# A change to a kernel

A Trainium2 kernel in raw Bass. Each change is traced through the code before it is run; then its result is given, and at the end why.

## The inputs

From the reference program:

~~~python
kernel_name = 'mk_seq_postln_d1_jaxref_r8_d5901f'
_drawn_inputs = setup_inputs
def setup_inputs(seed: int=0):
    np.random.seed(seed)
    _w = jnp.asarray
    def _L0_attn_setup():
        import jax, jax.numpy as jnp
        import numpy as np
        import math
        B, T, C = (2, 256, 256)
        NH, L = (16, 128)
        key = jax.random.key(seed)
        ks = jax.random.split(key, 7)
        s = 0.02
        return {'x': jax.random.normal(ks[0], (B, T, C), dtype=jnp.float32), 'W_lat': jax.random.normal(ks[1], (C, L), dtype=jnp.float32) * s, 'b_lat': jnp.zeros((L,), dtype=jnp.float32), 'W_d': jax.random.normal(ks[2], (C, NH * L), dtype=jnp.float32) * s, 'b_d': jnp.zeros((NH * L,), dtype=jnp.float32), 'W_proj': jax.random.normal(ks[3], (NH * L, C), dtype=jnp.float32) * s, 'b_proj': jnp.zeros((C,), dtype=jnp.float32)}
    _L0_attn_in = _L0_attn_setup()
    def _L0_ffn_setup():
        import jax, jax.numpy as jnp
        import numpy as np
        B, S, D, DFF = (4, 512, 256, 1024)
        CAPACITY_FACTOR = 0.5
        K = int(CAPACITY_FACTOR * S)
        key = jax.random.key(seed)
        ks = jax.random.split(key, 5)
        hidden_states = jax.random.normal(ks[0], (B, S, D), dtype=jnp.float32)
        router_weight = jax.random.normal(ks[1], (D,), dtype=jnp.float32) * 0.02
        router_bias = jnp.zeros((1,), dtype=jnp.float32)
        w1 = jax.random.normal(ks[2], (D, DFF), dtype=jnp.float32) * (1.0 / np.sqrt(D))
        b1 = jnp.zeros((DFF,), dtype=jnp.float32)
        w2 = jax.random.normal(ks[3], (DFF, D), dtype=jnp.float32) * (1.0 / np.sqrt(DFF))
        b2 = jnp.zeros((D,), dtype=jnp.float32)
        return {'hidden_states': hidden_states, 'router_weight': router_weight, 'router_bias': router_bias, 'w1': w1, 'b1': b1, 'w2': w2, 'b2': b2}
    _L0_ffn_in = _L0_ffn_setup()
    _d = {'L0_attn_x': _L0_attn_in['x'], 'L0_attn_W_lat': _L0_attn_in['W_lat'], 'L0_attn_b_lat': _L0_attn_in['b_lat'], 'L0_attn_W_d': _L0_attn_in['W_d'], 'L0_attn_b_d': _L0_attn_in['b_d'], 'L0_attn_W_proj': _L0_attn_in['W_proj'], 'L0_attn_b_proj': _L0_attn_in['b_proj'], 'L0_ffn_router_weight': _L0_ffn_in['router_weight'], 'L0_ffn_router_bias': _L0_ffn_in['router_bias'], 'L0_ffn_w1': _L0_ffn_in['w1'], 'L0_ffn_b1': _L0_ffn_in['b1'], 'L0_ffn_w2': _L0_ffn_in['w2'], 'L0_ffn_b2': _L0_ffn_in['b2']}
    _x0 = _d['L0_attn_x']
    _d['L0_attn_x'] = jax.random.normal(jax.random.fold_in(jax.random.key(seed), 1), (2, 512, 256), dtype=_x0.dtype)
    del _x0
    return _d
def setup_inputs(seed=0):
    import zlib
    import numpy as np
    out = dict(_drawn_inputs(seed))
    spreads = {'L0_attn_b_lat': (0.0, 0.1),
     'L0_attn_b_d': (0.0, 2.0),
     'L0_attn_b_proj': (0.0, 0.1),
     'L0_ffn_b1': (0.0, 0.596),
     'L0_ffn_b2': (0.0, 0.411)}
    factors = {'L0_attn_W_d': 6.639}
    for name, (base, spread) in spreads.items():
        noise = np.random.default_rng([zlib.crc32(name.encode()), seed]).standard_normal(out[name].shape)
        drawn = base * np.exp(spread * noise) if base else spread * noise
        out[name] = jnp.asarray(drawn.astype(out[name].dtype))
    for name, factor in factors.items():
        out[name] = (out[name] * factor).astype(out[name].dtype)
    return out
~~~

## The kernel

This version passes the check below. Parts that the changes do not touch are left out, as marked.

~~~python
import math
from contextlib import ExitStack
import concourse.bass as bass
from concourse import mybir
F32 = mybir.dt.float32
F32R = mybir.dt.float32r
BF16 = mybir.dt.bfloat16
ACT = mybir.ActivationFunctionType
ALU = mybir.AluOpType
P = 128
BATCH, SEQ, DIM = 2, 512, 256
HEADS, LAT = 16, 128
FFN = 1024
KEEP = SEQ // 2
TILES = SEQ // P
CH = DIM // P
FCH = FFN // P
RCH = KEEP // P
UNITS = BATCH * HEADS
SCALE = 1.0 / math.sqrt(LAT)
EPS = 1e-5
# ... lines 22 to 29 stand in the diff
        def sb(name, shape, dt=F32, stack=top):
            return stack.enter_context(nc.sbuf_tensor(name, shape, dt))
        def sem(name):
            return top.enter_context(nc.semaphore(name))
        x1 = sb("x1", [P, BATCH * TILES, DIM])
        W2_AT = CH * FFN
        WF_COLS = W2_AT + FCH * DIM
        wf_raw = sb("wf_raw", [P, WF_COLS])
        wf_hi, wf_lo = (sb(n, [P, WF_COLS], F32R) for n in ("wf_hi", "wf_lo"))
        still = sb("still", [P, SEQ], BF16)
        ident = sb("ident", [P, P])
        ones_bf = sb("ones_bf", [P, 1], BF16)
        mask_row = sb("mask_row", [P, SEQ])
        earlier = sb("earlier", [P, P], BF16)
        iota_row = sb("iota_row", [P, KEEP])
        iota_col = sb("iota_col", [P, RCH])
        B_LAT, B_ONE, BIASES = HEADS, HEADS + 1, HEADS + 1 + FCH
        bias_rows = sb("bias_rows", [BIASES, P])
        bias_cols = sb("bias_cols", [P, BIASES])
        bproj_all = sb("bproj_all", [P, DIM])
        b2_all = sb("b2_all", [P, DIM])
        rw_all = sb("rw_all", [P, DIM])
        rb_all = sb("rb_all", [P, 1])
        zero = sb("zero", [P, 512])
        minus_half = sb("minus_half", [P, TILES])
        negmax = sb("negmax", [P, 2, TILES])
        sums = sb("sums", [P, 2, TILES])
        rinv = sb("rinv", [P, 2, TILES])
# ... lines 58 to 65 left out
        score_row = sb("score_row", [P, SEQ])
        beats = sb("beats", [P, TILES, SEQ], BF16)
        ties = sb("ties", [P, TILES, P], BF16)
        rank_row = sb("rank_row", [P, SEQ])
# ... lines 70 to 77 left out
        selT = sb("selT", [P, BATCH, RCH, SEQ], F32R)
        bank = [top.enter_context(nc.psum_tensor(f"bank{i}", [P, 512], F32)) for i in range(6)]
        ps_s3, ps_s2, ps_s10, ps_t0, ps_t1, ps_y = bank
        ps_q = ps_s3
        ps_out = top.enter_context(nc.psum_tensor("ps_out", [P, TILES, DIM], F32))
        def sems(name):
            return [sem(f"{name}{b}") for b in range(BATCH)]
        x_in = [[sem(f"x_in{b}_{half}") for half in range(2)] for b in range(BATCH)]
# ... lines 86 to 103 left out
        scores_ready, negmax_done, exp_done, rinv_done = (
            sem(n) for n in ("scores_ready", "negmax_done", "exp_done", "rinv_done"))
        norm_act, norm_dve = sem("norm_act"), sem("norm_dve")
        pt_ready, pt_last_done, pt_hi_done, pt_lo_done = (
            sem(n) for n in ("pt_ready", "pt_last_done", "pt_hi_done", "pt_lo_done"))
        y_ready, y_hi_done, y_lo_done = sem("y_ready"), sem("y_hi_done"), sem("y_lo_done")
# ... lines 110 to 126 left out
        def wait(eng, s, value):
            if not isinstance(value, int) or value > 0:
                eng.wait_ge(s, value)
# ... lines 130 to 133 left out
        xT_hi = [sb(f"xT_hi{b}", [P, CH, SEQ], F32R, att) for b in range(BATCH)]
        xT_lo = [sb(f"xT_lo{b}", [P, CH, SEQ], F32R, att) for b in range(BATCH)]
        kT = [sb(f"kT{b}", [P, SEQ], F32, att) for b in range(BATCH)]
        kT_hi = [sb(f"kT_hi{b}", [P, SEQ], F32R, att) for b in range(BATCH)]
        kT_lo = [sb(f"kT_lo{b}", [P, SEQ], F32R, att) for b in range(BATCH)]
        k_hi = [sb(f"k_hi{b}", [P, TILES - 1, LAT], F32R, att) for b in range(BATCH)]
        k_lo = [sb(f"k_lo{b}", [P, TILES - 1, LAT], F32R, att) for b in range(BATCH)]
        k_last = [sb(f"k_last{b}", [P, LAT], F32, att) for b in range(BATCH)]
        wd_raw = [sb(f"wd_raw{s}", [P, CH, LAT], F32, att) for s in range(2)]
        wd_hi = [sb(f"wd_hi{s}", [P, CH, LAT], F32R, att) for s in range(2)]
        wd_lo = [sb(f"wd_lo{s}", [P, CH, LAT], F32R, att) for s in range(2)]
        wp_raw = [sb(f"wp_raw{s}", [P, DIM], F32, att) for s in range(2)]
        wp_hi = [sb(f"wp_hi{s}", [P, DIM], F32R, att) for s in range(2)]
        wp_lo = [sb(f"wp_lo{s}", [P, DIM], F32R, att) for s in range(2)]
        qT_first = [sb(f"qT_first{s}", [P, P], F32, att) for s in range(2)]
        qT_hi = [sb(f"qT_hi{s}", [P, SEQ], F32R, att) for s in range(2)]
        qT_lo = [sb(f"qT_lo{s}", [P, SEQ], F32R, att) for s in range(2)]
        yT_hi, yT_lo = sb("yT_hi", [P, SEQ], F32R, att), sb("yT_lo", [P, SEQ], F32R, att)
        probs = [sb(f"probs{s}", [P, P_COLS], F32, att) for s in range(2)]
        pT_last = sb("pT_last", [P, P], F32, att)
        pT_hi, pT_lo = sb("pT_hi", [P, PT_COLS], F32R, att), sb("pT_lo", [P, PT_COLS], F32R, att)
        att.close()
        xs_hi = sb("xs_hi", [P, BATCH, CH, KEEP], F32R)
        xs_lo = sb("xs_lo", [P, BATCH, CH, KEEP], F32R)
        hid = sb("hid", [P, FCH, KEEP])
        gelu_first = sb("gelu_first", [P, 1])
        hid_hi = sb("hid_hi", [P, BATCH, FCH, KEEP], F32R)
        hid_lo = sb("hid_lo", [P, BATCH, FCH, KEEP], F32R)
        net_hi = sb("net_hi", [P, BATCH, RCH, DIM], F32R)
        net_lo = sb("net_lo", [P, BATCH, RCH, DIM], F32R)
# ... lines 164 to 172 stand in the diff
            def live(self, k):
                return 0 <= self.fixed + k < UNITS
            def batch(self, k):
                return (self.fixed + k) // HEADS
            def place(self, k):
                return (self.fixed + k) % 2
            def use(self, k):
                return self.turn + (self.fixed + k) // 2
            def head(self, k):
                return self.p + (k - self.batch(k) * HEADS)
        LOOPS = [(3, 5)]
        LAST = UNITS + 2
        def periods(eng, body):
            p = -1
            for first, times in LOOPS + [(LAST, 0)]:
                for q in range(p, first):
                    body(Period(q, q, 0))
                if times:
                    with eng.Fori(0, times) as i:
                        for q in range(first, first + 2):
                            body(Period(i * 2 + q, q, i))
                p = first + 2 * times
        WAKING, AWAKE = 6, 3
        CONSTS = 6
        AT_OUT = HEADS + 1
        (AT_STATS, AT_VARIANCE, AT_APPLY, AT_SCORE, AT_TURN, AT_COMPARE, AT_COMPARE_2, AT_RANK,
         AT_SELECT, AT_SELECT_T) = range(AT_OUT + 1, AT_OUT + 11)
        WF_PERIODS = range(13, 29)
# ... lines 201 to 203 left out
        hidden_banks = [ps_s10, ps_s3, ps_s2, ps_y]
# ... lines 205 to 208 left out
        def scatter_bank(b, j):
            if b:
                return (ps_t0, ps_t1, ps_s2, ps_s3)[j][:, 0:DIM]
            return (ps_t0, ps_t1)[j // 2][:, (j % 2) * DIM:(j % 2 + 1) * DIM]
# ... lines 213 to 218 left out
        def _(sp):
            wd = W_d.rearrange("(c p) n -> p c n", p=P)
            def load_wd(unit, place, head):
                wait(sp, wd_split, unit - 1)
                sp.dma_start(wd_raw[place][:], wd[:, :, bass.ds(head * LAT, LAT)]).then_inc(wd_in[place], 16)
            def load_wp(unit, place, head):
                wait(sp, wp_split, unit - 1)
                sp.dma_start(wp_raw[place][:], W_proj[bass.ds(head * LAT, LAT), :]).then_inc(wp_in[place], 16)
# ... lines 227 to 239 left out
            for dst, src in ((bproj_all, b_proj), (b2_all, b2), (rw_all, router_w), (rb_all, router_b)):
                n = src.shape[0]
                sp.dma_start(dst[:], src.rearrange("(a n) -> a n", a=1).broadcast_to([P, n])).then_inc(rows_in, 16)
            def period(at):
                if at.live(3) and at.fixed >= -1:
                    load_wd(at.p + 3, at.place(3), at.head(3))
                if at.live(0) and at.fixed >= 1:
                    load_wp(at.p, at.place(0), at.head(0))
# ... lines 248 to 254 left out
            for b, j0, j1 in STORES:
                sp.wait_ge(ln_done[b], TILES + j1)
                sp.dma_start(out[b, j0 * P:j1 * P].rearrange("(j p) d -> p j d", p=P),
                             x1[:, b * TILES + j0:b * TILES + j1, :]).then_inc(stored[b], 16)
# ... lines 259 to 261 left out
        def _(pe):
            def product(dst, left, right, first=True, last=True, check=False):
                (lh, ll), (rh, rl) = left, right
                pe.matmul(dst, lh, rh, start=first, stop=False, skip_group_check=check)
                pe.matmul(dst, lh, rl, start=False, stop=False, skip_group_check=check)
                return pe.matmul(dst, ll, rh, start=False, stop=last, skip_group_check=check)
            def turn_x(b):
                for half in range(2):
                    pe.wait_ge(x_in[b][half], 16)
                    for c in range(CH):
                        dst = (ps_t0, ps_t1)[c]
                        if b and half == 0:
                            pe.wait_ge(x_split, c + 1)
                        for j in range(2 * half, 2 * half + 2):
                            last = pe.transpose(dst[:, j * P:(j + 1) * P],
                                                x_nat[:, b * TILES + j, c * P:(c + 1) * P], ident[:, :])
                        if half:
                            last.then_inc(x_turned, 1)
            def project_k(b):
# ... lines 281 to 284 left out
                for c in range(CH):
                    pe.wait_ge(x_split, CH * b + c + 1)
                    last = product(ps_kT, (wlat_hi[:, c, :], wlat_lo[:, c, :]),
                                   (xT_hi[b][:, c, :], xT_lo[b][:, c, :]), c == 0, c == CH - 1)
                last.then_inc(kT_ready, 1)
            def turn_k(b):
# ... lines 291 to 293 left out
                for j in range(TILES):
                    last = pe.transpose(ps_k[:, j * P:(j + 1) * P], kT[b][:, j * P:(j + 1) * P], ident[:, :])
                last.then_inc(k_turned, 1)
            def keep_awake(times):
                for _ in range(times):
# ... lines 299 to 304 left out
            pe.transpose(ps_s2[:, 0:BIASES], bias_rows[:, :], ident[0:BIASES, 0:BIASES]).then_inc(bias_turned, 1)
# ... lines 306 to 308 left out
            for c in range(CH):
                last = product(ps_q[:, :], (wd_hi[0][:, c, :], wd_lo[0][:, c, :]),
                               (xT_hi[0][:, c, :], xT_lo[0][:, c, :]), c == 0, c == CH - 1)
            last.then_inc(q_ready, 1)
            turn_x(1)
            turn_k(0)
            pe.wait_ge(bias_done, 1)
            def scores(at, js):
                p, b, s = at.p, at.batch(0), at.place(0)
                if at.fixed == b * HEADS:
                    pe.wait_ge(kT_split, b + 1)
                    pe.wait_ge(kT_done, b + 1)
                for j in js:
                    n = (j + 1) * P
                    dst = score_bank[j]
                    if j == 3:
                        wait(pe, q_lo_done, p + 1)
                    if j:
                        wait(pe, negmax_done, p * 4 - {3: 3, 2: 2, 1: 0}[j])
                    t = slice(j * P, (j + 1) * P)
                    if j:
                        last = product(dst, (qT_hi[s][:, t], qT_lo[s][:, t]), (kT_hi[b][:, 0:n], kT_lo[b][:, 0:n]))
                    else:
                        wait(pe, q_first_done, p + 1)
                        last = pe.matmul(dst, qT_first[s][:, :], kT[b][:, 0:P], start=True, stop=True)
                    if j != 1:
                        last.then_inc(scores_ready, 1)
            def turn(at, n):
                p, s = at.p, at.place(-1)
# ... lines 338 to 354 stand in the diff
                wait(pe, wd_split, at.p + 2)
                wait(pe, negmax_done, at.p * 4 + 1)
                for c in range(CH):
                    last = product(ps_q[:, :], (wd_hi[s][:, c, :], wd_lo[s][:, c, :]),
                                   (xT_hi[b][:, c, :], xT_lo[b][:, c, :]), c == 0, c == CH - 1)
                last.then_inc(q_ready, 1)
            def project(at):
                b, s = at.batch(-2), at.place(-2)
                head = at.fixed - 2 - b * HEADS
                wait(pe, wp_split, at.p - 1)
                wait(pe, y_lo_done, at.p - 1)
                if head == 0:
                    if b:
                        pe.wait_ge(out_taken, 2 * b)
                    else:
                        pe.wait_ge(k_split, BATCH)
                        pe.wait_ge(kT_done, BATCH)
                        pe.wait_ge(kT_split, BATCH)
                for j in range(TILES):
                    t = slice(j * P, (j + 1) * P)
                    last = product(ps_out[:, j, :], (yT_hi[:, t], yT_lo[:, t]), (wp_hi[s][:, :], wp_lo[s][:, :]),
                                   head == 0 and j % 2 == 0, head == HEADS - 1, True)
                    if j == 1 and at.fixed == LAST - 1:
                        last.then_inc(proj_half, 1)
                last.then_inc(proj_done, 1)
            def values(at):
                p, b = at.p, at.batch(-1)
                if at.fixed - 1 == b * HEADS:
# ... lines 383 to 396 stand in the diff
                    last = pe.transpose(dst[:, j * P:(j + 1) * P], score[:, b, j:j + 1].to_broadcast([P, P]), ident[:, :])
                last.then_inc(score_turned[b], 1)
            def rank_cols(b, dst):
                pe.wait_ge(compared[b], 3 * TILES - 1)
                for j in range(TILES):
                    for i in range(TILES):
                        pe.matmul(dst[:, j:j + 1], beats[:, i, j * P:(j + 1) * P], ones_bf[:, 0:1],
                                  start=(i == 0), stop=False)
                    last = pe.matmul(dst[:, j:j + 1], ties[:, j, :], ones_bf[:, 0:1], start=False, stop=True)
                last.then_inc(rank_ready[b], 1)
            def rank_rows(b, dst):
                pe.wait_ge(rank_done[b], 1)
                for j in range(TILES):
                    last = pe.transpose(dst[:, j * P:(j + 1) * P], rank[:, j:j + 1].to_broadcast([P, P]), ident[:, :])
                last.then_inc(rank_row_ready[b], 1)
            def gather(b, tiles=range(TILES)):
                pe.wait_ge(x1_split[b], 2)
                pe.wait_ge(negmax_done, 4 * UNITS)
                if b:
                    pe.wait_ge(xs_split[0], CH)
                    pe.wait_ge(gelu_done[0], FCH)
                for j in tiles:
                    pe.wait_ge(sel_done[b], j + 1)
                    for c in range(CH):
                        t, cs = b * TILES + j, slice(c * P, (c + 1) * P)
                        pe.matmul(chosen_bank(c), x1_hi[:, t, cs], sel[:, t, :], start=(j == 0), stop=False,
                                  skip_group_check=True)
                        last = pe.matmul(chosen_bank(c), x1_lo[:, t, cs], sel[:, t, :], start=False,
                                         stop=(j == TILES - 1), skip_group_check=True)
                        if j == TILES - 1:
                            last.then_inc(gathered[b], 1)
            def hidden(b, fs):
                for f in fs:
# ... lines 430 to 438 left out
                    for c in range(CH):
                        w = slice(c * FFN + f * P, c * FFN + (f + 1) * P)
                        last = product(hidden_bank(f), (wf_hi[:, w], wf_lo[:, w]),
                                       (xs_hi[:, b, c, :], xs_lo[:, b, c, :]), c == 0, c == CH - 1)
                    last.then_inc(hid_ready[b], 1)
            def start_net():
# ... lines 445 to 447 left out
                for r in range(RCH):
                    for part in (b2_hi, b2_lo):
                        pe.matmul(ps_out[:, 2 * r:2 * r + 2, :], ones_row[:, :],
                                  part[:, :].unsqueeze(1).broadcast_to([1, BATCH, DIM]), start=part is b2_hi,
                                  stop=False, skip_group_check=True)
            def net_out(b, r, fs=range(FCH)):
                for f in fs:
                    if r == 0:
                        pe.wait_ge(hid_split[b], f + 1)
                    w = slice(W2_AT + f * DIM, W2_AT + (f + 1) * DIM)
                    t = slice(r * P, (r + 1) * P)
                    last = product(net_bank(b, r), (hid_hi[:, b, f, t], hid_lo[:, b, f, t]),
                                   (wf_hi[:, w], wf_lo[:, w]), False, f == FCH - 1, True)
                    if f == FCH - 1:
                        last.then_inc(net_ready[b], 1)
            def scatter(b):
# ... lines 464 to 470 left out
                for q in range(RCH):
                    pe.wait_ge(net_split[b], q + 1)
                    for j in range(TILES):
                        one = selT[:, b, q, j * P:(j + 1) * P]
                        dst, first = scatter_bank(b, j), q == 0 and (b > 0 or j % 2 == 0)
                        pe.matmul(dst, one, net_hi[:, b, q, :], start=first, stop=False, skip_group_check=True)
                        last = pe.matmul(dst, one, net_lo[:, b, q, :], start=False, stop=(q == RCH - 1),
                                         skip_group_check=True)
                        if q == RCH - 1 and (b or j % 2):
                            last.then_inc(scattered[b], 1)
            def period(at):
                if at.live(0):
# ... lines 483 to 487 left out
                if at.live(-1):
                    turn(at, 0)
                    turn(at, 1)
                if at.live(0):
                    scores(at, (1, 0))
                if at.live(1) and at.fixed >= 0:
                    queries(at)
                if at.live(1):
                    if at.live(-1):
# ... lines 497 to 499 left out
                    if at.live(-2):
                        project(at)
                else:
# ... lines 503 to 506 left out
                    if at.live(-2):
                        project(at)
                    if at.live(-1):
                        turn(at, 2)
                if at.live(-1):
                    values(at)
                if at.fixed in (AT_TURN, AT_SELECT, AT_RANK):
                    pe.wait_ge(pt_lo_done, at.p * 3 - 1)
                if at.fixed == AT_TURN:
                    turn_scores(0, ps_t1)
                if at.fixed == AT_RANK:
                    rank_cols(0, ps_t1)
                if at.fixed == AT_SELECT:
                    rank_rows(0, ps_t1)
# ... lines 521 to 525 left out
            turn_scores(1, ps_t0)
# ... lines 527 to 529 left out
            rank_cols(1, ps_t0)
            rank_rows(1, ps_t1)
# ... lines 532 to 538 left out
        def _(act):
            def split_queries(k, place, head):
                wait(act, q_ready, k + 1)
                wait(act, scores_ready, k * 3 - 3)
                bias = bias_cols[:, bass.ds(head, 1)]
                act.activation(qT_first[place][:, :], ps_q[:, 0:P], ACT.Identity, bias=bias,
                               scale=1.0).then_inc(q_first_done, 1)
                act.activation(qT_hi[place][:, P:], ps_q[:, P:], ACT.Identity, bias=bias,
                               scale=1.0).then_inc(q_hi_done, 1)
            def x_high(b):
                for c in range(CH):
                    act.wait_ge(x_turned, CH * b + c + 1)
                    act.copy(xT_hi[b][:, c, :], (ps_t0, ps_t1)[c][:, :]).then_inc(x_hi_done, 1)
            def kT_high(b):
                act.wait_ge(*((kT_done, b + 1) if b else (kT_ready, 1)))
                act.activation(kT_hi[b][:, :], ps_kT, ACT.Identity, bias=bias_cols[:, B_LAT:B_LAT + 1],
                               scale=1.0).then_inc(kT_hi_done, 1)
            def k_high(b):
                act.wait_ge(k_turned, b + 1)
                act.copy(k_last[b][:, :], ps_k[:, SEQ - P:]).then_inc(k_last_done, 1)
                act.copy(k_hi[b][:, :, :], ps_k[:, 0:SEQ - P].rearrange("p (j l) -> p j l", l=LAT)).then_inc(k_hi_done, 1)
            x_high(0)
            act.wait_ge(bias_done, 1)
            kT_high(0)
            split_queries(0, 0, 0)
            x_high(1)
            k_high(0)
            def exps(at, js):
                s = at.place(0)
                for j in js:
                    wait(act, negmax_done, at.p * 4 + 4 - j)
                    act.activation(p_tile(s, j), p_tile(s, j), ACT.Exp, bias=negmax[:, s, j:j + 1],
# ... lines 571 to 579 stand in the diff
                    wait(act, y_ready, p - 1)
                    wait(act, proj_done, p - 2)
                    act.copy(yT_hi[:, :], ps_y[:, :]).then_inc(y_hi_done, 1)
                if at.fixed - 1 == AT_TURN:
                    row_of_scores(0, ps_t1)
                if at.fixed - 1 == AT_RANK:
                    col_of_ranks(0, ps_t1)
                if at.fixed - 1 == AT_SELECT:
                    row_of_ranks(0, ps_t1)
                if at.fixed == 1:
                    k_high(1)
                if at.live(-1):
                    wait(act, y_ready, p - 1)
                    turned(at, 0)
                    turned(at, 1)
                if at.fixed == UNITS:
                    act.wait_ge(consts, CONSTS)
                    act.activation(gelu_first[:, :], zero[:, 0:1], ACT.Gelu_apprx_tanh)
# ... lines 598 to 607 stand in the diff
                    act.mul(p_tile(at.place(0), 3), p_tile(at.place(0), 3),
                            rinv[:, at.place(0), 3:4]).then_inc(norm_act, 1)
                if at.fixed == 0:
                    kT_high(1)
                if at.fixed in (AT_COMPARE_2, AT_RANK):
                    x1_high(0, at.fixed - AT_COMPARE_2)
            def x1_high(b, half):
                t = slice(b * TILES + 2 * half, b * TILES + 2 * half + 2)
                act.wait_ge(ln_done[b], 2 * half + 2)
                act.copy(x1_hi[:, t, :], x1[:, t, :]).then_inc(x1_hi_done[b], 1)
            def row_of_scores(b, src):
                act.wait_ge(score_turned[b], 1)
                if b:
                    act.wait_ge(compared[0], 3 * TILES - 1)
                act.copy(score_row[:, :], src[:, :]).then_inc(score_row_done[b], 1)
                act.activation(half_tanh[:, b, :], score[:, b, :], ACT.Tanh, bias=0.0, scale=0.5).then_inc(tanh_done[b], 1)
            def row_of_ranks(b, src):
                act.wait_ge(rank_row_ready[b], 1)
                if b:
                    act.wait_ge(selT_done[0], RCH)
                act.copy(rank_row[:, :], src[:, :]).then_inc(rank_row_done[b], 1)
            def col_of_ranks(b, src):
                act.wait_ge(rank_ready[b], 1)
                if b:
                    act.wait_ge(sel_done[0], TILES)
                    act.wait_ge(rank_row_ready[0], 1)
                act.copy(rank[:, :], src[:, 0:TILES]).then_inc(rank_done[b], 1)
            def gelu(b, f):
# ... lines 636 to 640 left out
            def hidden_high(b, f):
                act.wait_ge(gelu_done[b], f + 1)
                act.copy(hid_hi[:, b, f, :], hid[:, f, :]).then_inc(hid_hi_done[b], 1)
# ... lines 644 to 651 left out
            def chosen(b):
                for c in range(CH):
                    act.wait_ge(gathered[b], c + 1)
                    act.copy(xs_hi[:, b, c, :], chosen_bank(c)).then_inc(xs_hi_done[b], 1)
            def net_high(b, r):
                act.wait_ge(net_ready[b], r + 1)
                act.copy(net_hi[:, b, r, :], net_bank(b, r)).then_inc(net_hi_done[b], 1)
            periods(act, period)
            hidden_layer(0)
            row_of_scores(1, ps_t0)
# ... lines 662 to 664 left out
            col_of_ranks(1, ps_t0)
            row_of_ranks(1, ps_t1)
# ... lines 667 to 676 left out
        def _(dve):
            def queries_low(k, place, head):
                wait(dve, q_hi_done, k + 1)
                dve.scalar_tensor_tensor(qT_lo[place][:, P:], ps_q[:, P:], bias_cols[:, bass.ds(head, 1)],
                                         qT_hi[place][:, P:].bitcast(F32), ALU.add, ALU.subtract).then_inc(q_lo_done, 1)
            dve.memset(still[:, :], 0.0).then_inc(still_filled, 1)
            def x_low(b, c):
                dve.wait_ge(x_hi_done, CH * b + c + 1)
                dve.tensor_tensor(xT_lo[b][:, c, :], (ps_t0, ps_t1)[c][:, :],
                                  xT_hi[b][:, c, :].bitcast(F32), ALU.subtract).then_inc(x_split, 1)
# ... lines 687 to 689 left out
                                  ALU.add).then_inc(kT_done, 1)
            def kT_low(b):
                dve.wait_ge(kT_hi_done, b + 1)
                dve.scalar_tensor_tensor(kT_lo[b][:, :], ps_kT, bias_cols[:, B_LAT:B_LAT + 1],
                                         kT_hi[b][:, :].bitcast(F32), ALU.add, ALU.subtract).then_inc(kT_split, 1)
            def k_low(b):
                dve.wait_ge(k_hi_done, b + 1)
                dve.tensor_tensor(k_lo[b][:, :, :], ps_k[:, 0:SEQ - P].rearrange("p (j l) -> p j l", l=LAT),
                                  k_hi[b][:, :, :].bitcast(F32), ALU.subtract).then_inc(k_split, 1)
            dve.wait_ge(wlat_in, 16)
            dve.tensor_copy(wlat_hi[:], wlat_raw[:]).then_inc(wlat_hi_done, 1)
            dve.wait_ge(wlat_hi_done, 1)
            dve.tensor_tensor(wlat_lo[:], wlat_raw[:], wlat_hi[:].bitcast(F32), ALU.subtract).then_inc(wlat_split, 1)
            for c in range(CH):
                x_low(0, c)
            dve.wait_ge(bias_turned, 1)
            dve.tensor_copy(bias_cols[:, :], ps_s2[:, 0:BIASES]).then_inc(bias_done, 1)
            dve.wait_ge(bias_done, 1)
            kT_low(0)
            kT_bias(0)
            queries_low(0, 0, 0)
            x_low(1, 0)
            dve.wait_ge(mask_done, 1)
            def maxima(at, js):
                s = at.place(0)
                for j in js:
                    dve.tensor_tensor_reduce(p_tile(s, j), score_bank[j], mask_row[:, (TILES - 1 - j) * P:],
                                             -SCALE, -MASKED, ALU.add, ALU.min,
# ... lines 718 to 725 stand in the diff
                    wait(dve, scores_ready, p * 3 + 1)
                if at.live(-2):
                    wait(dve, y_hi_done, p - 1)
                    dve.tensor_tensor(yT_lo[:, :], ps_y[:, :], yT_hi[:, :].bitcast(F32),
                                      ALU.subtract).then_inc(y_lo_done, 1)
                if at.live(0):
                    maxima(at, (3,))
                early_piece(at)
                if at.live(0):
                    wait(dve, scores_ready, p * 3 + 2)
                if at.live(-1):
                    turned(at, 0)
                if at.live(0):
                    maxima(at, (2,))
                    wait(dve, scores_ready, p * 3 + 3)
                if at.live(-1):
                    turned(at, 1)
                if at.fixed == UNITS:
                    chosen_low(0)
                if at.live(0):
                    maxima(at, (1, 0))
# ... lines 747 to 768 stand in the diff
                if at.fixed == AT_STATS:
                    take_out(0, 1)
                if at.fixed == AT_VARIANCE:
                    layernorm_stats(0, 0, 1)
                if at.fixed == AT_APPLY:
                    layernorm_apply(0, 0, 0)
                if at.fixed == AT_SCORE:
                    router_dots(0, 0)
                if at.fixed == AT_TURN:
                    router_scores(0)
                if at.fixed == AT_COMPARE:
                    compare(0, (0,))
                if at.fixed == AT_COMPARE_2:
                    compare(0, (2,))
                if at.fixed == AT_SELECT:
                    select(0, range(0, 2))
                if at.fixed == AT_SELECT_T:
                    select_turned(0, 0)
            def late_piece(at):
                if at.fixed == 1:
                    kT_low(1)
                if at.fixed == AT_OUT:
                    take_out(0, 0)
                if at.fixed == AT_STATS:
                    layernorm_stats(0, 0, 0)
                if at.fixed == AT_VARIANCE:
                    for half in range(2):
                        variance(0, 0, half)
# ... lines 797 to 809 left out
            def take_out(b, half):
                dve.wait_ge(*((proj_half, 1) if b and half == 0 else (proj_done, (b + 1) * HEADS)))
                dve.wait_ge(x1_started, b + 1)
                t = slice(b * TILES + 2 * half, b * TILES + 2 * half + 2)
                dve.tensor_tensor(x1[:, t, :], ps_out[:, 2 * half:2 * half + 2, :], x1[:, t, :],
                                  ALU.add).then_inc(out_taken, 1)
            def layernorm_stats(b, which, half):
                k = which * BATCH + b
                tiles = range(2 * half, 2 * half + 2)
                if which == 0:
                    dve.wait_ge(out_taken, 2 * b + half + 1)
                for j in tiles:
# ... lines 822 to 824 left out
            def variance(b, which, half):
# ... lines 826 to 830 left out
                t = slice(2 * half, 2 * half + 2)
                dve.tensor_scalar(ve[:, k, t], mv[:, k, t, 1], EPS, None, ALU.add).then_inc(var_done[b], 1)
            def layernorm_apply(b, which, half):
                k = which * BATCH + b
                dve.wait_ge(rstd_done[b], 2 * which + half + 1)
                for j in range(2 * half, 2 * half + 2):
                    r = x1[:, b * TILES + j, :]
                    dve.tensor_scalar(r, r, mv[:, k, j, 0:1], rstd[:, k, j:j + 1],
                                      ALU.subtract, ALU.mult).then_inc(ln_done[b], 1)
            def router_dots(b, half):
                if b == 0:
                    dve.wait_ge(consts, CONSTS)
                for j in range(2 * half, 2 * half + 2):
                    dve.wait_ge(ln_done[b], j + 1)
                    dve.scalar_tensor_tensor(sel[:, b * TILES + j, :], x1[:, b * TILES + j, :], 1.0,
                                             rw_all[:, :], ALU.mult, ALU.mult,
# ... lines 847 to 850 left out
            def compare(b, tiles):
# ... lines 852 to 854 left out
                for t in tiles:
# ... lines 856 to 858 left out
                    if own < SEQ:
                        dve.tensor_scalar(beats[:, t, own:], score_row[:, own:], mine, None,
                                          ALU.is_le).then_inc(compared[b], 1)
                    dve.scalar_tensor_tensor(ties[:, t, :], score_row[:, t * P:own], mine, earlier[:, :],
                                             ALU.is_equal, ALU.mult).then_inc(compared[b], 1)
            def select(b, tiles):
                dve.wait_ge(rank_done[b], 1)
                for j in tiles:
# ... lines 867 to 872 left out
            def weights(b):
                dve.wait_ge(tanh_done[b], 1)
                dve.tensor_scalar(weight[:, b, :], half_tanh[:, b, :], 0.5, 0.5, ALU.mult, ALU.add).then_inc(weight_done[b], 1)
            def chosen_low(b):
                for c in range(CH):
                    dve.wait_ge(xs_hi_done[b], c + 1)
                    dve.tensor_tensor(xs_lo[:, b, c, :], chosen_bank(c),
                                      xs_hi[:, b, c, :].bitcast(F32), ALU.subtract).then_inc(xs_split[b], 1)
            def net_low(b, r):
                dve.wait_ge(net_hi_done[b], r + 1)
                dve.tensor_tensor(net_lo[:, b, r, :], net_bank(b, r), net_hi[:, b, r, :].bitcast(F32),
                                  ALU.subtract).then_inc(net_split[b], 1)
            def add_up(b, j):
# ... lines 886 to 890 left out
                dve.scalar_tensor_tensor(r, scatter_bank(b, j),
                                         weight[:, b, j:j + 1], r, ALU.mult, ALU.add,
# ... lines 893 to 910 left out
            for f in range(FCH):
                dve.wait_ge(hid_hi_done[1], f + 1)
                dve.tensor_tensor(hid_lo[:, 1, f, :], hid[:, f, :], hid_hi[:, 1, f, :].bitcast(F32),
                                  ALU.subtract).then_inc(hid_split[1], 1)
# ... lines 915 to 923 left out
            for half in range(2):
                for j in range(2 * half, 2 * half + 2):
                    add_up(1, j)
                t = slice(2 * half, 2 * half + 2)
                dve.wait_ge(sum_done[1], 2 * half + 2)
                dve.tensor_scalar(minus_mean[:, t], z_sum[:, t], -1.0 / DIM, None,
                                  ALU.mult).then_inc(minus_mean_done, 1)
            for half in range(2):
                t = slice(2 * half, 2 * half + 2)
                dve.wait_ge(squares_done, 2 * half + 2)
                dve.tensor_scalar(ve[:, 2 * BATCH - 1, t], squares[:, t], 1.0 / DIM, EPS,
                                  ALU.mult, ALU.add).then_inc(var_done[1], 1)
            for half in range(2):
                dve.wait_ge(rstd_done[1], 2 + half + 1)
                for j in range(2 * half, 2 * half + 2):
                    z = x1[:, TILES + j, :]
                    dve.tensor_scalar(z, z, minus_mean[:, j:j + 1], rstd[:, 2 * BATCH - 1, j:j + 1],
                                      ALU.add, ALU.mult).then_inc(ln_done[1], 1)
        @block.gpsimd
        def _(pool):
            def split(hi, lo, src, hi_done, split_done, number):
                nothing = zero[0:src.shape[0], 0:src.free_size()]
                if len(src.shape) == 3:
                    nothing = nothing.rearrange("p (a c) -> p a c", a=src.shape[1])
                pool.tensor_tensor(hi, src, nothing, ALU.add).then_inc(hi_done, 1)
                wait(pool, hi_done, number + 1)
                pool.tensor_tensor(lo, src, hi.bitcast(F32), ALU.subtract).then_inc(split_done, 1)
            def split_wd(unit, place, use):
                wait(pool, wd_in[place], (use + 1) * 16)
                wait(pool, q_ready, unit - 1)
                split(wd_hi[place][:], wd_lo[place][:], wd_raw[place][:], wd_hi_done, wd_split, unit)
            pool.memset(ident[:, :], 0.0).then_inc(filled, 1)
            pool.memset(zero[:, :], 0.0).then_inc(filled, 1)
            pool.wait_ge(filled, 2)
            pool.affine_select(out=ident[:, :], in_=ident[:, :], compare_op=ALU.not_equal, fill=1.0, base=0,
# ... lines 959 to 963 left out
            last = mask_row[:, SEQ - P:]
            pool.affine_select(out=last, in_=last, compare_op=ALU.is_ge, fill=MASKED, base=0,
# ... lines 966 to 968 left out
            def period(at):
                if at.live(2):
                    split_wd(at.p + 2, at.place(2), at.use(2))
                if at.live(-1):
                    s = at.place(-1)
                    wait(pool, wp_in[s], (at.use(-1) + 1) * 16)
                    wait(pool, proj_done, at.p - 2)
# ... lines 976 to 988 left out
                if at.fixed in WF_PERIODS:
# ... lines 990 to 993 left out
                    part = slice(n * WF_PART, (n + 1) * WF_PART)
# ... lines 995 to 1009 left out
            def inverse_deviation(b, which, half):
                k = which * BATCH + b
                t = slice(2 * half, 2 * half + 2)
# ... lines 1013 to 1015 left out
            def x1_low(b, half):
                t = slice(b * TILES + 2 * half, b * TILES + 2 * half + 2)
                pool.wait_ge(x1_hi_done[b], half + 1)
                pool.tensor_tensor(x1_lo[:, t, :], x1[:, t, :], x1_hi[:, t, :].bitcast(F32),
                                   ALU.subtract).then_inc(x1_split[b], 1)
# ... lines 1021 to 1024 left out
            def hidden_low(f):
                pool.wait_ge(hid_hi_done[0], f + 1)
                pool.tensor_tensor(hid_lo[:, 0, f, :], hid[:, f, :], hid_hi[:, 0, f, :].bitcast(F32),
                                   ALU.subtract).then_inc(hid_split[0], 1)
# ... lines 1029 to 1043 left out
def kernel(**inputs):
# ... lines 1045 to 1053 left out
    out = nc.dram_tensor("out", (BATCH, SEQ, DIM), F32, kind="ExternalOutput").ap()
# ... lines 1055 to 1057 left out
~~~

## The check

Each version is built for the chip and then run in the instruction-level simulator with its race detector on. The run must end, and the outputs must be finite and agree with the reference within bounds. A version can fail by a data race, a semaphore race, a deadlock, NaN or inf, wrong values, a read of memory that it has not written, or a refusal by the build. The simulator fills memory that was never written with NaN and refuses most reads of bytes that still belong to an earlier tile. The race detector takes semaphore waits and drains, with what follows from them, as order. Queue order serves between TensorE's matmuls and transposes, except in the row-tile case below; on another engine it does not order a compute instruction's write after an earlier compute instruction's read, whatever the distance. It also counts as data races, when nothing orders them, two engines on one PSUM bank and 32-partition quadrant, reads included; two matmuls from different row tiles of one tiling mode into one bank and quadrant; and two Pool instructions in which different Q7 cores both read or both write the same 16 partitions, the cores being counted from each operand's start partition. A wait on an engine's compute instruction covers its earlier compute instructions. Most reads of SBUF or PSUM bytes last written under another tensor's name are refused, padding included.

## Change 1, to the kernel above

~~~diff
--- before.py
+++ after.py
@@ -22,8 +22,8 @@
 MASKED = -1.0e38
 P_OFF = [P * (j * (j + 1) // 2) for j in range(TILES)]
 P_COLS = P * TILES * (TILES + 1) // 2
-PT_OFF = {2: 0, 1: 2 * P, 0: 5 * P}
-PT_COLS = 9 * P
+PT_SLOT = {0: range(2, 10, 2), 1: range(0, 15, 5), 2: range(7, 11, 2)}
+PT_COLS = 11 * P
 def mk_layer_kernel(nc, x, W_lat, b_lat, W_d, b_d, W_proj, b_proj, router_w, router_b,
                     w1, b1, w2, b2, out):
     with ExitStack() as top:
@@ -164,9 +164,20 @@
         def p_tile(s, j):
             return probs[s][:, P_OFF[j]:P_OFF[j] + (j + 1) * P]
         score_bank = {3: ps_s3[:, :], 2: ps_s2[:, 0:3 * P], 1: ps_s10[:, 2 * P:4 * P], 0: ps_s10[:, 0:P]}
-        turns = [([0], ps_t0, ps_t0[:, :], slice(PT_OFF[0], PT_OFF[0] + 4 * P)),
-                 ([1], ps_t1, ps_t1[:, 0:3 * P], slice(PT_OFF[1], PT_OFF[1] + 3 * P)),
-                 ([3, 2], ps_t0, ps_t0[:, P:3 * P], slice(PT_OFF[2], PT_OFF[2] + 2 * P))]
+        turns = [([(3, 0), (3, 2), (3, 1), (3, 3)], ps_t0, 8, 1),
+                 ([(2, 1), (2, 0), (2, 2)], ps_t1, 5, 1),
+                 ([(1, 1), (0, 0), (1, 0)], ps_t0, 0, 2)]
+        for tiles, _, slot, step in turns:
+            for a, (j, i) in enumerate(tiles):
+                assert j == 3 and i == 3 or PT_SLOT[i][j - i] == slot + a * step
+        def turned_from(n):
+            return turns[n][1][:, 0:3 * P].rearrange("p (a c) -> p a c", c=P)
+        def turned_to(pT, n):
+            _, _, slot, step = turns[n]
+            return pT[:, :].rearrange("p (a c) -> p a c", c=P)[:, slot:slot + 2 * step + 1:step, :]
+        def values_of(pT, i, j0, j1):
+            slots = PT_SLOT[i][j0 - i:j1 - i]
+            return pT[:, :].rearrange("p (a c) -> p a c", c=P)[:, slots[0]:slots[-1] + 1:slots.step, :]
         class Period:
             def __init__(self, p, fixed, turn):
                 self.p, self.fixed, self.turn = p, fixed, turn
@@ -338,17 +349,19 @@
                 tiles, dst, _, _ = turns[n]
                 if n == 0:
                     wait(pe, norm_act, p)
+                    wait(pe, pt_last_done, p - 1)
+                elif n == 1:
+                    wait(pe, norm_dve, p * 3 - 2)
+                else:
                     wait(pe, norm_dve, p * 3)
+                    wait(pe, pt_last_done, p)
                 wait(pe, pt_lo_done, p * 3 - (3, 4, 2)[n])
                 if n == 1 and at.fixed - 1 in (AT_TURN, AT_SELECT, AT_RANK):
                     pe.wait_ge({AT_TURN: score_row_done, AT_SELECT: rank_row_done, AT_RANK: rank_done}[at.fixed - 1][0], 1)
                 if at.fixed == 1 and n < CH:
                     pe.wait_ge(x_split, CH + n + 1)
-                a = 0
-                for i in tiles:
-                    for j in range(i, TILES):
-                        last = pe.transpose(dst[:, a:a + P], p_tile(s, j)[:, i * P:(i + 1) * P], ident[:, :])
-                        a += P
+                for a, (j, i) in enumerate(tiles):
+                    last = pe.transpose(dst[:, a * P:(a + 1) * P], p_tile(s, j)[:, i * P:(i + 1) * P], ident[:, :])
                 last.then_inc(pt_ready, 1)
             def queries(at):
                 b, s = at.batch(1), at.place(1)
@@ -383,14 +396,18 @@
                     pe.wait_ge(k_split, b + 1)
                     pe.wait_ge(k_last_done, b + 1)
                 wait(pe, y_lo_done, p - 1)
-                for i in range(TILES - 1):
-                    wait(pe, pt_lo_done, p * 3 - 2 + i)
-                    n = (TILES - i) * P
-                    t = slice(PT_OFF[i], PT_OFF[i] + n)
-                    product(ps_y[:, SEQ - n:], (k_hi[b][:, i, :], k_lo[b][:, i, :]),
-                            (pT_hi[:, t], pT_lo[:, t]), i == 0, False)
+                def keys(i, j0, j1, first=False, last=False):
+                    return product(ps_y[:, j0 * P:j1 * P], (k_hi[b][:, i, :], k_lo[b][:, i, :]),
+                                   (values_of(pT_hi, i, j0, j1), values_of(pT_lo, i, j0, j1)), first, last, True)
+                wait(pe, pt_lo_done, p * 3 - 1)
+                keys(2, 2, 4, first=True)
                 wait(pe, pt_last_done, p)
-                pe.matmul(ps_y[:, SEQ - P:], k_last[b][:, :], pT_last[:, :], start=False, stop=True).then_inc(y_ready, 1)
+                pe.matmul(ps_y[:, SEQ - P:], k_last[b][:, :], pT_last[:, :], start=False, stop=False,
+                          skip_group_check=True)
+                keys(0, 2, 4)
+                wait(pe, pt_lo_done, p * 3)
+                keys(1, 1, 4)
+                keys(0, 0, 2, last=True).then_inc(y_ready, 1)
             def turn_scores(b, dst):
                 pe.wait_ge(score_done[b], 1)
                 for j in range(TILES):
@@ -571,9 +588,9 @@
                                    scale=-1.0, accum_out=sums[:, s, j:j + 1]).then_inc(exp_done, 1)
             def turned(at, n):
                 wait(act, pt_ready, at.p * 3 - 2 + n)
-                if n == 2:
-                    act.copy(pT_last[:, :], ps_t0[:, 0:P]).then_inc(pt_last_done, 1)
-                act.copy(pT_hi[:, turns[n][3]], turns[n][2]).then_inc(pt_hi_done, 1)
+                act.copy(turned_to(pT_hi, n), turned_from(n)).then_inc(pt_hi_done, 1)
+                if n == 0:
+                    act.copy(pT_last[:, :], ps_t0[:, 3 * P:]).then_inc(pt_last_done, 1)
             def period(at):
                 p = at.p
                 if at.live(-2):
@@ -598,10 +615,10 @@
                     chosen(0)
                 if at.live(0):
                     exps(at, (3, 2))
+                if at.live(-1):
+                    turned(at, 2)
                 if at.live(1) and at.fixed >= 0:
                     split_queries(p + 1, at.place(1), at.head(1))
-                if at.live(-1):
-                    turned(at, 2)
                 if at.live(0):
                     exps(at, (1, 0))
                     wait(act, rinv_done, p + 1)
@@ -718,8 +735,8 @@
                                              accum_out=negmax[:, s, j:j + 1]).then_inc(negmax_done, 1)
             def turned(at, n):
                 wait(dve, pt_hi_done, at.p * 3 - 2 + n)
-                _, _, src, dst = turns[n]
-                dve.tensor_tensor(pT_lo[:, dst], src, pT_hi[:, dst].bitcast(F32), ALU.subtract).then_inc(pt_lo_done, 1)
+                dve.tensor_tensor(turned_to(pT_lo, n), turned_from(n), turned_to(pT_hi, n).bitcast(F32),
+                                  ALU.subtract).then_inc(pt_lo_done, 1)
             def period(at):
                 p = at.p
                 if at.live(0):
@@ -747,22 +764,26 @@
                 if at.fixed == 0:
                     x_low(1, 1)
                     k_low(0)
+                if at.live(-1):
+                    turned(at, 2)
                 if at.live(1) and at.fixed >= 0:
                     queries_low(p + 1, at.place(1), at.head(1))
                 if at.fixed == 0:
                     kT_bias(1)
-                if at.live(-1):
-                    turned(at, 2)
                 s = at.place(0)
                 if at.live(0):
                     wait(dve, exp_done, p * 4 + 4)
                     dve.reciprocal(rinv[:, s, :], sums[:, s, :]).then_inc(rinv_done, 1)
+                    wait(dve, rinv_done, p + 1)
+                    normalise(at, (2,))
                 late_piece(at)
                 if at.live(0):
-                    wait(dve, rinv_done, p + 1)
-                    for j in (2, 1, 0):
-                        dve.tensor_scalar(p_tile(s, j), p_tile(s, j), rinv[:, s, j:j + 1], None,
-                                          ALU.mult).then_inc(norm_dve, 1)
+                    normalise(at, (1, 0))
+            def normalise(at, js):
+                s = at.place(0)
+                for j in js:
+                    dve.tensor_scalar(p_tile(s, j), p_tile(s, j), rinv[:, s, j:j + 1], None,
+                                      ALU.mult).then_inc(norm_dve, 1)
             def early_piece(at):
                 if at.fixed == 1:
                     k_low(1)
~~~

### Trace

1. Hunks in order.
- Constants: `PT_OFF` becomes `PT_SLOT` (0: 2,4,6,8; 1: 0,5,10; 2: 7,9); `PT_COLS` 9P to 11P, so `pT_hi`, `pT_lo` grow 1 KiB each per partition.
- `turns`: turn 0 carries row 3 (ps_t0), turn 1 row 2 (ps_t1), turn 2 rows 1 and 0 (ps_t0); new strided 3-D views; a build assert.
- PE `turn`: new waits on `norm_dve`, `pt_last_done`.
- PE `values`: new order of products into ps_y, new `pt_lo_done` waits.
- ACT `turned`: `pT_last` is now copied at n=0 from `ps_t0[:, 3P:]`, after the `pT_hi` copy.
- ACT period: `turned(at, 2)` moves ahead of `split_queries`.
- DVE `turned`: strided views.
- DVE period: `turned(at, 2)` moves ahead of `queries_low`; tile 2 is normalised before `late_piece`.

2. Does the assert hold? Turn 0, slot 8 step 1: (3,0): `PT_SLOT[0][3]`=8; (3,2): `PT_SLOT[2][1]`=9; (3,1): `PT_SLOT[1][2]`=10; (3,3) exempt. Turn 1, slot 5: (2,1)=5, (2,0)=6, (2,2)=7. Turn 2, slot 0 step 2: (1,1)=0, (0,0)=2, (1,0)=4. All equal. The highest slot, 10, lies inside 11 slots. The growth of 2 KiB is small; the total cannot be formed from the printed lines.

3. Are read slots written? `turned_to` gives 8:11, 5:8, 0:5:2, three blocks each, matching `turned_from` [P,3,P]. `keys(2,2,4)` reads 7,9; `keys(0,2,4)` reads 6,8; `keys(1,1,4)` reads 0,5,10; `keys(0,0,2)` reads 2,4. Slots 1 and 3 are never read. The steps, 256 and 640 elements, stay inside the partition row. Output widths 256, 256, 384, 256 match the moving sizes.

4. Does ps_y accumulate correctly? The first matmul has `start=True` on columns 256:512. The Trainium skill, "PSUM — Partial Sum Buffer", states that such a matmul clears the written-bits of the whole bank, and that a later matmul overwrites where the bit is clear and adds where it is set. The `k_last` matmul adds on 384:512, `keys(0,2,4)` adds on 256:512. The first matmul of `keys(1,1,4)` overwrites 128:256 and adds on 256:512. `keys(0,0,2)` overwrites 0:128 and adds on 128:256. Block 0 gets key tile 0, block 1 tiles 0,1, block 2 tiles 0,1,2, block 3 all four: the causal sums are complete.

5. PE waits on normalisation. Period p turns unit p-1. ACT normalises tile 3 once per unit, so `norm_act >= p` covers turn 0. DVE increments for unit u are 3u+1 (j=2), 3u+2, 3u+3. Turn 1 waits 3p-2: at p=1 that is 1, at p=7 it is 19, at p=32 it is 94, each tile 2 of unit p-1. Turn 2 waits 3p, tiles 1 and 0. These waits are exact.

6. PE waits in `values`. `pt_lo_done` reaches 3p-2+n at turn n. `p * 3 - 1` covers turns 0 and 1 (slots 5 to 10); `p * 3` covers slots 0,2,4 before `keys(1,1,4)`. Each DVE step waited on `pt_hi_done`, so `pT_hi` is covered as well. `pt_last_done >= p` precedes the read of `pT_last`. Before ACT overwrites `pT_hi` and `pT_last`, `wait(act, y_ready, p - 1)` covers the previous `values`, whose last matmul carries the increment.

7. PE overwriting the transpose banks. Turn 0 waits `pt_lo_done` 3p-3, turn 2 of the previous period, the last DVE read of ps_t0. Turn 2 waits 3p-2 and `wait(pe, pt_last_done, p)`, so both readers of turn 0 have finished. Turn 1 waits 3p-4, the previous read of ps_t1. No TensorE write meets a reader.

8. ACT and DVE on ps_t0 at n=0. In the passing version the `pT_last` copy stood before the copy that incremented `pt_hi_done`, so the DVE wait covered it. Now ACT runs:
`act.copy(turned_to(pT_hi, n), turned_from(n)).then_inc(pt_hi_done, 1)`
`act.copy(pT_last[:, :], ps_t0[:, 3 * P:]).then_inc(pt_last_done, 1)`.
DVE runs `wait(dve, pt_hi_done, at.p * 3 - 2 + n)` and then reads `turned_from(0)`, `ps_t0[:, 0:384]`. At p=1 the wait is for 1, met by the first copy. The second copy reads `ps_t0[:, 384:512]`, same bank, all 128 partitions, and comes after that increment.

9. Does any other DVE wait order the second copy before the DVE read? In the DVE period ahead of `turned(at, 0)` stand `scores_ready` p*3+1, `y_hi_done` p-1, the waits of `early_piece`, and `scores_ready` p*3+2.
- `y_hi_done` comes from the ACT copy of `yT_hi`, which precedes `turned(at, 0)` on ACT, so it covers `pT_last` copies of earlier periods only.
- `scores_ready` 3p+1 and 3p+2 come from j=3 and j=2. The PE period holds an `at.live(0)` block before `turn(at, 0)` (lines 483 to 487, left out); `scores(at, (1, 0))` follows the turns, and `if j != 1` makes it the third increment. The PE waits for `pt_last_done >= p` stand in turn 2 and `values`, both later in the period; turn 0 waits only for p-1.
- At p=1 `early_piece` calls `k_low(1)`, waiting on `k_hi_done` 2, from `k_high(1)`, which ACT issues before `turned(at, 0)`.
No printed DVE line waits on `pt_last_done`. In the other direction, the ACT copy has no wait between it and the `pT_hi` copy, so it is not ordered after the DVE read. The Trainium skill, "PSUM — Partial Sum Buffer", states that a ScalarE read and a VectorE read of one bank and quadrant collide even on disjoint columns, and the check counts that pair as a data race. The pair first exists at p=1 and recurs through p=32.

10. Do the moved `turned(at, 2)` calls close a cycle? ACT now needs `pt_ready` 3p before `split_queries(p+1)`. PE turn 2 needs `norm_dve` 3p (previous period), `pt_last_done` p and `pt_lo_done` 3p-2, all produced ahead of those points on ACT and DVE. Its call inside the `at.live(1)` branch is at lines 497 to 499, left out. Between it and `queries` no printed wait asks for `q_first_done` p+2 or `q_lo_done` p+2; those are asked in period p+1. `scores(at, (1, 0))` needs `q_first_done` p+1, from the previous period. The printed lines form no cycle.

11. Neighbours on DVE. `normalise(at, (2,))` follows `wait(dve, rinv_done, p + 1)`, which orders it after the reciprocal and, through `exp_done` 4p+4, after all exps. `normalise(at, (1, 0))` comes behind the same wait. `split_queries` and `queries_low` keep their own waits on ps_q. At n=2 ACT has one read of ps_t0 only, covered by `pt_hi_done`.

12. Weighing. Slots, accumulation and counts agree, and no deadlock shows. A build refusal of the strided float32r operands is possible; the Trainium skill does not say, and no printed line shows one. The fault that holds on every schedule is that of steps 8 and 9: the ACT copy into `pT_last` and the DVE subtraction read bank ps_t0 with no order between them, from period 1 on. The forecast is a data race reported as a PSUM bank conflict.

Verdict before the run: it fails with a data race (chance of passing: 5 in 100).

### Result

The version failed with a data race.

~~~text
PsumBankConflict: PSUM bank conflict (core 0): DVE READ(bank3) and the earlier Activation READ(bank3) both use PSUM bank 3, partitions 0-31, and nothing orders them: the earlier instruction is Activation instruction #21 and engine DVE is only synchronized with Activation instructions through #20.
Prior Instruction I-2500 : ACT TensorCopy out=[dt.float32@pT_last_set:[[128, 128], [1, 128]]] in=[dt.float32@bank3_set+384:[[512, 128], [1, 128]]]  update:S[pt_last_done]++1
Current Instruction I-3317 : DVE TensorTensor wait:S[pt_hi_done]>=1 out=[dt.float32r@pT_lo_set+1024:[[1408, 128], [1, 384]]] in=[dt.float32@bank3_set:[[512, 128], [1, 384]], dt.float32@pT_hi_set+1024:[[1408, 128], [1, 384]]] op=AluOpType.subtract  update:S[pt_lo_done]++1
~~~

## Trying a fix

Steps 8 and 9 found this fault: Activation #21 is the `pT_last` read of bank3, while DVE's `pt_hi_done>=1` covers Activation only through #20, the `pT_hi` copy. Restoring the `pT_last` copy to the front lets that existing wait cover both reads.

~~~diff
--- before.py
+++ after.py
@@ -589,7 +589,7 @@
             def turned(at, n):
                 wait(act, pt_ready, at.p * 3 - 2 + n)
-                act.copy(turned_to(pT_hi, n), turned_from(n)).then_inc(pt_hi_done, 1)
                 if n == 0:
                     act.copy(pT_last[:, :], ps_t0[:, 3 * P:]).then_inc(pt_last_done, 1)
+                act.copy(turned_to(pT_hi, n), turned_from(n)).then_inc(pt_hi_done, 1)
             def period(at):
                 p = at.p
~~~

The copy that increments `pt_hi_done` now comes last on ACT, so the DVE wait also covers the `pT_last` read in every period. Both copies still follow `pt_ready` and `y_ready`; counts and space are unchanged, and no wait is added that could close a cycle. The remaining risk is a fault hidden behind the first: the new accumulation order in `ps_y`, the strided operands, or an order resting on left-out lines. Chance of passing: 88 in 100.

The patched version passed the check.

The pass confirms that the restored copy order orders the reported pair and that no second fault shows in the simulator; the patched version was not run on a chip. The patch cures the fault and keeps the whole change except the order of the two ACT copies. A DVE wait on `pt_last_done` at n=0 would be another place to mend.

## Why change 1 failed

The deciding rule is the check's: two engines on one PSUM bank and quadrant race unless something orders them, reads included. A wait on an engine's compute instruction covers its earlier compute instructions. Before the change, the increment that DVE awaited stood on ACT's last read of the bank in that turn.

On a chip, where the two reads overlap in time, the Trainium skill, "PSUM — Partial Sum Buffer", gives `PSUM_COLLISION`, status 1004 and mostly wrong data for the readers (not run).

The trace in hindsight. Steps 8 and 9 decided it and hold.

Step 9 rested on left-out lines for where `scores_ready` 3p+1 and 3p+2 are raised; the message bears out that neither orders the pair. Step 10 rested on left-out lines for the call of turn 2, and step 2 could not form the space total.

The first run settles the doubt of step 12, since the build accepted the strided float32r operands and the larger tiles. The patched version differs from the failing one only in the copy order, and its pass agrees with the slots, accumulation and waits of steps 3 to 7, 10 and 11 in the simulator.

To carry over. When one engine accesses a PSUM bank and quadrant more than once and another engine waits before its own access there, check that the wait covers the last of those accesses, by an increment on it or on a later compute instruction of that engine, or that something else orders the rest. Disjoint columns within a bank and quadrant do not separate the two engines.
